# Two graph-attention layers, each followed by a routed mixture of experts

A Trainium2 kernel in raw Bass, and a series of changes to it. Each change is traced through the code, then its result is given.

The kernel takes 128 graphs in 32 groups of four through a software-pipelined `graph_layer`, in which sync loads groups, the tensor engine and scalar engine form the attention, vector computes residuals, statistics and routing, and gpsimd adds the reciprocal deviations and scatters rows to DRAM by expert. Sync then loads the sorted rows tile by tile: 155 tiles in the first mixture, and 160 tiles as 40 quads in the second. In the second mixture a quad passes through `xq`, `xnq`, the PSUM banks and `oq`, and gpsimd scatters it to the output. Every cross-engine order is an explicit semaphore count: `tile_in` for loads, `dst` and `scattered` for the sorted rows, and `stored` for the final rows and the reuse of `xq` and `oq`.

## The inputs

The reference program's inputs, by name, type and shape:

~~~text
x: float32 [128, 128, 128]
adj: int32 [128, 128]
L0_gnn_W: float32 [128, 128]
L0_gnn_a: float32 [256, 1]
L0_ffn_gamma: float32 [128]
L0_ffn_beta: float32 [128]
L0_ffn_Wr: float32 [128, 8]
L0_ffn_br: float32 [8]
L0_ffn_W1: float32 [8, 128, 256]
L0_ffn_b1: float32 [8, 256]
L0_ffn_W2: float32 [8, 256, 128]
L0_ffn_b2: float32 [8, 128]
L1_gnn_W: float32 [128, 128]
L1_gnn_a: float32 [256, 1]
L1_ffn_router_w: float32 [32, 128]
L1_ffn_router_b: float32 [32]
L1_ffn_W1: float32 [32, 128, 32]
L1_ffn_b1: float32 [32, 32]
L1_ffn_W2: float32 [32, 32, 128]
L1_ffn_b2: float32 [32, 128]
~~~

## The kernel

This version passes the check below. Parts that the changes do not touch are left out, as marked.

~~~python
from contextlib import ExitStack
import concourse.bass as bass
from concourse import mybir
F32 = mybir.dt.float32
BF16 = mybir.dt.bfloat16
I32 = mybir.dt.int32
U32 = mybir.dt.uint32
ALU = mybir.AluOpType
ACT = mybir.ActivationFunctionType
AX = mybir.AxisListType
P = 128
NGRAPH = 128
G = 4
T = G * P
NG = NGRAPH // G
NTOK = NGRAPH * P
E0, H0 = 8, 256
E1, H1 = 32, 32
EPS = 1e-5
SLOPE = (0.2, 0.01)
MASKED = -(2.0 ** 100)
REGION = NTOK + 2 * P
NB = (E0 * (E0 - 1) // 2, E1)
NTILE = (NTOK // P + NB[0] - 1, NTOK // P + NB[1])
QUADS = NTILE[1] // 4
SECOND = {i: i - 2 for i in range(3, QUADS + 2)}
SECOND[1] = 0
DUMMY = (NB[0] // 2 * REGION, NB[1] // 2 * REGION)
ROW = 132
WLO, WHI, RS, ID = 128, 129, 130, 131
RA = ROW
NOWHERE = 1 << 20
EW = H0 + 2
PW = 2 * EW
VW = H1 + 1 + P
XW = P + 1
TWOS = [(t, 2) for t in range(0, NTILE[0] - 1, 2)] + [(t, 1) for t in range(NTILE[0] // 2 * 2, NTILE[0])]
OF_TILE = [(j, t - a) for j, (a, k) in enumerate(TWOS) for t in range(a, a + k)]
NX, NS, ND = 7, 10, 4
APART = 6
def first_of_two(n):
    return 0 if n % NS < (n - APART) % NS else 1
BATCH = [[(2 * b, 2) for b in range(NG // 2)] for l in range(2)]
ORDER = [(l * NG + g, k) for l in range(2) for g, k in BATCH[l]]
OF_GROUP = {g + d: b for b, (g, k) in enumerate(ORDER) for d in range(k)}
LAST = {g + k - 1: b for b, (g, k) in enumerate(ORDER)}
def parts(b):
    g, k = ORDER[b]
    i = g % NG + k - 1 + 6
    if k < 4:
        return i, i, i, i + 1
    return (i, i + 1, i + 2, i + 3) if i < NG - 1 else (i, i + 1, i + 1, i + 2)
PART = [[{parts(b)[p]: b for b in range(len(ORDER)) if ORDER[b][0] // NG == l} for p in range(4)] for l in range(2)]
RB = 4 * G
LOGITS = (T - G * E0, T - G * E1)
def program(nc, x, adj, W_0, a_0, gamma, beta, Wr, br, W1_0, b1_0, W2_0, b2_0,
            W_1, a_1, rw, rb, W1_1, b1_1, W2_1, b2_1, out):
    with ExitStack() as ctx:
        def sb(name, shape, dt=F32):
            return ctx.enter_context(nc.sbuf_tensor(name, shape, dt))
        sems = {}
        def sem(name):
            if name not in sems:
                sems[name] = ctx.enter_context(nc.semaphore(name))
            return sems[name]
        def after(eng, name, n, per=1, k=None):
            if n >= 0:
                eng.wait_ge(sem(name), per * n + (per if k is None else k))
        bank = [ctx.enter_context(nc.psum_tensor(f"bank{i}", [P, T], F32)) for i in range(8)]
        TP, XP, HB, SM = bank[0], bank[1], bank[4], bank[7]
        SB, AB = bank[2:4], bank[5:7]
        xs0 = nc.dram_tensor("xs0", [DUMMY[0] + P, ROW], F32, kind="Internal").ap()
        xs1 = nc.dram_tensor("xs1", [DUMMY[1] + P, ROW], F32, kind="Internal").ap()
        xs = (xs0, xs1)
        x2d = nc.dram_tensor("x2d", [NTOK, XW], F32, kind="Internal").ap()
        wpd = nc.dram_tensor("wpd", [NB[0] * P, PW], F32, kind="Internal").ap()
# ... lines 77 to 186 left out
        with ExitStack() as early:
            def raw(name, shape, dt=F32):
                return early.enter_context(nc.sbuf_tensor(name, shape, dt))
# ... lines 190 to 194 left out
            w1g = raw("w1g", [P, E0 * H0])
            b2raw = raw("b2raw", [P, E0 * P])
            v1raw = raw("v1raw", [P, E1 * H1])
        NXI, NW, NO = 20, 6, 14
        with ExitStack() as first_mixture:
            def fm(name, shape):
                return first_mixture.enter_context(nc.sbuf_tensor(name, shape, F32))
            xi = [fm(f"xi{s}", [P, ROW]) for s in range(NXI)]
            wt = [fm(f"wt{s}", [P, PW]) for s in range(NW)]
            xn = [fm(f"xn{s}", [P, P]) for s in range(2)]
            xnT = [fm(f"xnT{s}", [P, P]) for s in range(2)]
            hT = [fm(f"hT{s}", [P, 4, P]) for s in range(2)]
            xr = [fm(f"xr{s}", [P, P]) for s in range(3)]
            ya = [fm(f"ya{s}", [P, P]) for s in range(2)]
            ob = fm("ob", [P, NO, XW])
            st2 = [fm(f"st2_{s}", [P, 6]) for s in range(2)]
            mv2 = [fm(f"mv2_{s}", [P, 2, 2]) for s in range(2)]
            ve2 = fm("ve2", [P, 2])
        TX = [bank[0][:, 0:P], bank[1][:, 0:P]]
        HID = [bank[2][:, :].rearrange("p (j s) -> p j s", j=4), bank[3][:, :].rearrange("p (j s) -> p j s", j=4)]
        YB = [bank[4][:, 0:2 * P], bank[5][:, 0:2 * P]]
        NXQ, NOQ, NVQ = 12, 8, 5
        xq = [sb(f"xq{s}", [P, G, ROW]) for s in range(NXQ)]
        xnq = sb("xnq", [P, G, P])
        xnqT = sb("xnqT", [P, T])
        vq = [sb(f"vq{s}", [P, G, H1 + 1]) for s in range(NVQ)]
        oq = [sb(f"oq{s}", [P, G, P]) for s in range(NOQ)]
        TQ, HQ, YQ = bank[0], bank[1:3], bank[3:5]
        def numbers(engine, ap, top):
            return nc.values_load_multi_w_load_instructions(
                ap, engines=[engine], min_val=0, max_val=top,
                skip_runtime_bounds_check_because="the table is made from counts of rows")[1]
        def column(engine, l, k, t, top):
            n = min(8, NTILE[l] - t)
            return numbers(engine, tab[l][2 * k + t // P:2 * k + t // P + 1, t % P:t % P + n], top)
        def rows_out(t):
            j = OF_TILE[t][0]
            return sem(f"x2_out{j % 8}"), 16 * sum(TWOS[a][1] for a in range(j % 8, j + 1, 8))
        vflat = vt[:, :, :].rearrange("p e c -> p (e c)")
        def g4(t):
            return t[:, :].rearrange("p (g f) -> p g f", g=G)
        block = ctx.enter_context(nc.Block())
        @block.sync
        def _(sp):
            def const(name, dst_, src):
                sp.dma_start(dst_, src).then_inc(sem(name), 16)
            def load(n):
                l, g = divmod(n, NG)
                after(sp, "x1", n - NX)
                sp.dma_start(xb[n % NX][:, :, 0:(P, XW)[l]], xg[l][g]).then_inc(sem(f"x_in{n % NX}"), 16)
            def fills(l, half):
                sp.wait_ge(sem("fill_row"), l + 1)
                for r in numbers(mybir.EngineType.SP, filli[l][0:1, 16 * half:min(16 * half + 16, NB[l])], DUMMY[l] - P):
                    sp.dma_start(xs[l][bass.ds(r, P), :], pad[:, :]).then_inc(sem(f"filled{l}"), 16)
            def scattered(l):
                for s in range(NS):
                    uses = sum(1 for n in range((l + 1) * NG) if n % NS == s)
                    sp.wait_ge(sem(f"scattered{s}"), 16 * G * uses)
                sp.wait_ge(sem(f"filled{l}"), 16 * (NB[l] + 1))
            load(0)
            const("graph_in", wraw[0][:, 0:P], W_0)
            const("graph_in", wraw[1][:, 0:P], W_1)
            for l, a in enumerate((a_0, a_1)):
                const("graph_in", arow[:, l, :, :], a.rearrange("(o k f) u -> o k (f u)", o=1, k=2).broadcast_to([P, 2, P]))
            const("adj_in", adj_i[:, :], adj)
            load(1)
            const("route_in", gcol[:, :], gamma.rearrange("(p u) -> p u", u=1))
            const("route_in", bcol[:, :], beta.rearrange("(p u) -> p u", u=1))
            const("route_in", wr_sb[:, :], Wr)
            const("route_in", brrow[:, :], br.rearrange("(u e) -> u e", u=1).broadcast_to([P, E0]))
            const("route_in", rw_row[:, :], rw)
            const("route_in", cl[1][:, :], rb.rearrange("(u e) -> u e", u=1).broadcast_to([P, E1]))
            const("w1_in", w1raw[:, :].rearrange("p (e h) -> p e h", e=E0), W1_0.rearrange("e d h -> d e h"))
            const("w1_in", b1row[:, :], b1_0.rearrange("e (c p) -> (e c) p", c=2))
            for n in range(2, NX):
                load(n)
            for c in range(2):
                const("w2_in", w2s[:, c * E0 * P:(c + 1) * E0 * P].rearrange("p (e d) -> p e d", e=E0),
                      W2_0[:, c * P:(c + 1) * P, :].rearrange("e p d -> p e d"))
            const("b2_in", b2raw[:, :], b2_0.rearrange("(u e) d -> u (e d)", u=1).broadcast_to([P, E0 * P]))
            const("v_in", v1raw[:, :].rearrange("p (e h) -> p e h", e=E1), W1_1.rearrange("e d h -> d e h"))
            sp.wait_ge(sem("vt_zero"), 1)
            const("v2_in", vt[0:H1, :, H1 + 1:VW], W2_1.rearrange("e h d -> h e d"))
            const("v2_in", vt[H1:H1 + 1, :, H1 + 1:VW], b2_1.rearrange("(u e) d -> u e d", u=1))
            sp.dma_start(vt[0:H1, :, H1], b1_1.rearrange("e h -> h e"), allow_slow_non_contiguous=True).then_inc(sem("v2_in"), 16)
            sp.wait_ge(sem("pad"), 2)
            for l in range(2):
                sp.dma_start(xs[l][DUMMY[l]:DUMMY[l] + P, :], pad[:, :]).then_inc(sem(f"filled{l}"), 16)
            pairs = [(a, b) for a in range(E0) for b in range(a + 1, E0)]
            for n in range(NX, NG):
                load(n)
                if n == NX + 1:
                    sp.wait_ge(sem("w1c"), 1)
                    sp.wait_ge(sem("spare"), 4)
                for k in range(max(2 * (n - NX - 1), 0), min(2 * (n - NX - 1) + 2, len(pairs))):
                    for h in range(2):
                        sp.dma_start(wpd[k * P:(k + 1) * P, h * EW:(h + 1) * EW],
                                     w1c[:, pairs[k][h], :]).then_inc(sem("wpd"), 16)
            fills(0, 0)
            scattered(0)
            sp.wait_ge(sem("wpd"), 16 * 2 * len(pairs))
            sp.wait_ge(sem("table"), 1)
            for t in range(NTILE[0]):
                if t >= NXI:
                    sp.wait_ge(*rows_out(t - NXI))
                if t % 8 == 0:
                    row = column(mybir.EngineType.SP, 0, 0, t, DUMMY[0])
                    wrow = column(mybir.EngineType.SP, 0, 1, t, (NB[0] - 1) * P)
                sp.dma_start(xi[t % NXI][:, :], xs0[bass.ds(row[t % 8], P), :]).then_inc(sem(f"tile_in{t % NXI}"), 16)
                after(sp, "gelu", t - NW)
                sp.dma_start(wt[t % NW][:, :], wpd[bass.ds(wrow[t % 8], P), :]).then_inc(sem(f"wt_in{t % NW}"), 16)
            for t in range(NTILE[0] - 15, NTILE[0], 2):
                sp.wait_ge(*rows_out(t))
            for n in range(NG, 2 * NG):
                load(n)
            fills(1, 0)
            scattered(1)
            sp.wait_ge(sem("table"), 2)
            for t in range(NTILE[1]):
                j, q = divmod(t, 4)
                if q == 0 and j >= NXQ:
                    sp.wait_ge(sem(f"stored{(j - NXQ) % NOQ}"), 16 * G * ((j - NXQ) // NOQ + 1))
                if t % 8 == 0:
                    row = column(mybir.EngineType.SP, 1, 0, t, DUMMY[1])
                sp.dma_start(xq[j % NXQ][:, q, :], xs1[bass.ds(row[t % 8], P), :]).then_inc(sem(f"tile_in{j % NXQ}"), 16)
            for s in range(NOQ):
                uses = sum(1 for j in range(QUADS) if j % NOQ == s)
                sp.wait_ge(sem(f"stored{s}"), 16 * G * uses)
        @block.gpsimd
        def _(pool):
            pool.memset(ident[:, :], 0.0).then_inc(sem("zeroed"), 1)
            pool.wait_ge(sem("zeroed"), 1)
            pool.affine_select(out=ident[:, :], in_=ident[:, :], compare_op=ALU.not_equal, fill=1.0, base=0,
                               pattern=[[-1, P]], channel_multiplier=1).then_inc(sem("ident"), 1)
            pool.memset(neghalf[:, :], -0.5)
            for h in range(2):
                pool.memset(eps[:, h, h * G:(h + 1) * G], EPS)
                pool.memset(eps[:, h, (1 - h) * G:(2 - h) * G], EPS * EPS / (1.0 + EPS))
            pool.memset(eps1[:, :], EPS).then_inc(sem("eps"), 1)
            def spreads(l, i):
                n = l * NG + i
                enters, leaves = l == 0 and i + 1 < NG, i >= 5
                h = first_of_two(n + 1)
                after(pool, "moments", n + 1)
                if enters:
                    after(pool, "xn_g", n + 1 - NS)
                if leaves:
                    m = n - 5
                    s = m % NS
                    if m >= NS:
                        pool.wait_ge(sem(f"scattered{s}"), 16 * G * (m // NS))
                after(pool, "rstd", n)
                own = slice(0, 2 * G) if enters and leaves else slice(h * G, (h + 1) * G) if enters else slice((1 - h) * G, (2 - h) * G)
                e = eps[:, h, own] if l == 0 else eps1[:, :]
                v = var[:, own] if l == 0 else mv[:, :, 1]
                pool.tensor_tensor(ve[:, own], v, e, ALU.add).then_inc(sem("var_eps"), 1)
                after(pool, "var_eps", n + 1)
                if enters and leaves:
                    low, high = sorted([(n + 1) % NS, s])
                    column_ = [RA, RS] if low != s else [RS, RA]
                    (whole, half, row) = staged[:, low:high + 1:high - low, :, RS].ap
                    lower = staged[:, low, :, column_[0]]
                    to = bass.AP(tensor=lower.tensor, offset=lower.offset,
                                 ap=[list(whole), [half[0] + column_[1] - column_[0], 2], list(row)])
                    pool.tensor_tensor(to, ve[:, :].rearrange("p (h g) -> p h g", h=2),
                                       neghalf[:, :].rearrange("p (h g) -> p h g", h=2), ALU.pow).then_inc(sem("rstd"), 1)
                else:
                    to = stag[(n + 1) % NS][:, :, RA] if enters else stag[s][:, :, RS]
                    pool.tensor_tensor(to, ve[:, own], neghalf[:, own], ALU.pow).then_inc(sem("rstd"), 1)
                if leaves:
                    pool.iota(stag[s][:, :, ID].bitcast(I32), pattern=[[P, G]], base=T * (i - 5),
                              channel_multiplier=1).then_inc(sem("ids"), 1)
            pool.wait_ge(sem("eps"), 1)
            spreads(0, -1)
            for e in range(E0):
                pool.memset(powers[:, e:e + 1], 2.0 ** (E0 - 1 - e))
# ... lines 371 to 380 left out
                               pattern=[[1, P]], channel_multiplier=-1)
            pool.wait_ge(sem("pad"), 1)
            pool.memset(pad[:, ID:ID + 1].bitcast(I32), NOWHERE).then_inc(sem("pad"), 1)
            pool.memset(vt[:, :, :], 0.0).then_inc(sem("vt_zero"), 1)
            def scatter(n, half):
                l, g = divmod(n, NG)
                s, b = n % NS, OF_GROUP[n]
                after(pool, "dst", b)
                after(pool, "ids", n)
                for q in (2 * half, 2 * half + 1):
                    c = (n - ORDER[b][0]) * G + q
                    pool.indirect_dma_start(out=xs[l], out_offset=bass.IndirectOffsetOnAxis(ap=dst[b % ND][:, c:c + 1], axis=0),
                                            in_=stag[s][:, q, 0:ROW], in_offset=None).then_inc(sem(f"scattered{s}"), 16)
            def graph_layer(l):
                leave = {}
                step = 0
                for g, k in BATCH[l]:
                    for d in range(k):
                        step = max(step + 1, parts(OF_GROUP[l * NG + g])[3])
                        leave[step] = g + d
                for i in range(max(leave) + 1):
                    if (0, 5)[l] <= i < NG + 5 - 2 * l:
                        spreads(l, i)
                    if l == 1 and NG + 2 <= i < NG + 4:
                        spreads(l, i + 1)
                    if l == 0 and i == 3:
                        pool.wait_ge(sem("b2_in"), 16)
                        pool.tensor_scalar(b2s[:, :], b2raw[:, :], -1.0, None, ALU.add).then_inc(sem("b2_less"), 1)
                    if i in leave:
                        scatter(l * NG + leave[i], 0)
                        scatter(l * NG + leave[i], 1)
            graph_layer(0)
            def rows_leave(j, half):
                a, k = TWOS[j]
                after(pool, "x2_rstd", j)
                for t in range(a + half, min(a + half + 1, a + k)):
                    pool.indirect_dma_start(out=x2d, out_offset=bass.IndirectOffsetOnAxis(ap=xi[t % NXI][:, ID:ID + 1].bitcast(U32), axis=0),
                                            in_=ob[:, t % NO, :], in_offset=None, bounds_check=NTOK - 1,
                                            oob_is_err=False).then_inc(sem(f"x2_out{j % 8}"), 16)
            for j in range(len(TWOS) + 1):
                if j < len(TWOS):
                    a, k = TWOS[j]
                    after(pool, "ob", a + k - 1)
                    after(pool, "x2_rstd", j - 1)
                    pool.tensor_tensor(ve2[:, 0:k], mv2[j % 2][:, 0:k, 1], eps[:, 0, 0:k], ALU.add).then_inc(sem("x2_ve"), 1)
                if j > 0:
                    rows_leave(j - 1, 0)
                if j < len(TWOS):
                    after(pool, "x2_ve", j)
                    pool.tensor_tensor(ob[:, a % NO:a % NO + k, P], ve2[:, 0:k], neghalf[:, 0:k], ALU.pow).then_inc(sem("x2_rstd"), 1)
# ... lines 431 to 433 left out
            for j in range(QUADS):
                after(pool, "oq", j)
                for q in range(4):
                    pool.indirect_dma_start(out=orow, out_offset=bass.IndirectOffsetOnAxis(
                        ap=xq[j % NXQ][:, q, ID:ID + 1].bitcast(U32), axis=0),
                        in_=oq[j % NOQ][:, q, :], in_offset=None, bounds_check=NTOK - 1,
                        oob_is_err=False).then_inc(sem(f"stored{j % NOQ}"), 16)
        @block.vector
        def _(dve):
            links = [0]
            def link(op):
                op.then_inc(sem("link"), 1)
                links[0] += 1
                dve.wait_ge(sem("link"), links[0])
            def settled():
                dve.wait_ge(sem("link"), links[0])
            def mark(op):
                op.then_inc(sem("link"), 1)
                links[0] += 1
                return op
            def stats(half, src):
                for q in range(G):
                    last = dve.bn_stats(st[:, half * G + q, :], src[:, q, 0:P])
                mark(last)
            def stats1(m):
                for q in range(G):
                    last = dve.bn_stats(st[:, q, :], stag[m % NS][:, q, 0:P])
                link(last)
                after(dve, "var_eps", m + APART - 1)
                for q in range(G):
                    last = dve.bn_aggr(mv[:, q, :], st[:, q, :])
                last.then_inc(sem("moments"), 1)
            def spread_parts(i):
                enters, leaves = i + 1 < NG, i >= 5
                h = first_of_two(i + 1)
                own = slice(0, 2 * G) if enters and leaves else slice(h * G, (h + 1) * G) if enters else slice((1 - h) * G, (2 - h) * G)
                def one():
                    settled()
                    mark(dve.tensor_tensor(dm[:, own], st[:, own, 1], st[:, own, 4], ALU.subtract))
                    mark(dve.tensor_tensor(sm[:, own], st[:, own, 2], st[:, own, 5], ALU.add))
                def two():
                    settled()
                    mark(dve.scalar_tensor_tensor(qm[:, own], dm[:, own], 0.25, dm[:, own], ALU.mult, ALU.mult))
                def three():
                    settled()
                    after(dve, "var_eps", i)
                    dve.scalar_tensor_tensor(var[:, own], sm[:, own], 1.0 / P, qm[:, own], ALU.mult, ALU.add).then_inc(sem("moments"), 1)
                return one, two, three
            dve.wait_ge(sem("x_in0"), 16)
            stats(first_of_two(0), xb[0])
# ... lines 484 to 517 left out
            def tables(part):
                if part == 1:
                    return numbers_ready()
                for s in range(2):
                    dve.memset(hqT[s][H1:H1 + 1, :], 1.0)
# ... lines 523 to 550 left out
            def weights(n, moments=()):
# ... lines 552 to 554 left out
                for q in range(G):
                    last = dve.scalar_tensor_tensor(pm[:, q, :], p1[:, q, :], 0.0, p2[:, q, :], ALU.max, ALU.max,
                                                    accum_out=rsum[:, q:q + 1])
                    if q == 3:
                        last.then_inc(sem("pm"), 1)
                    if q % 2 and moments:
                        moments[q // 2]()
                after(dve, "pm", n)
                dve.reciprocal(rinv[n % 3][:, :], rsum[:, :]).then_inc(sem("rinv"), 1)
            def residual(n):
                l = n // NG
                after(dve, "er", n)
                if n >= NS:
                    dve.wait_ge(sem(f"scattered{n % NS}"), 16 * G * (n // NS))
                to = stag[n % NS][:, :, 0:P]
                if l == 0:
                    link(dve.scalar_tensor_tensor(qq[:, :, :], ee[:, :, :], 1.0, xb[n % NX][:, :, 0:P], ALU.min, ALU.add))
                    dve.tensor_tensor(to, qq[:, :, :], rl[:, :, :], ALU.add).then_inc(sem("x1"), 1)
                else:
                    dve.tensor_tensor(to, xb[n % NX][:, :, 0:P], rl[:, :, :], ALU.add).then_inc(sem("x1"), 1)
            def scores(n):
                l = n // NG
                after(dve, "s_ps", n)
                after(dve, "exps", n - 1)
                link(dve.reduce_max(nmax[:, :], g4(SB[n % 2]), AX.X, negate=True))
                dve.scalar_tensor_tensor(nm[:, :], nmax[:, :], SLOPE[l], nmax[:, :], ALU.mult, ALU.min).then_inc(sem("nm"), 1)
            def ge3(t, k, E):
                return t[:, 0:k * G * E].rearrange("p (g e) -> p g e", e=E)
            def logits(n):
                E = (E0, E1)[n // NG]
                g, k = ORDER[OF_GROUP[n]]
                after(dve, "lg_ps", n)
                after(dve, "rstd", n + APART)
                o = (n - g) * G
                dve.tensor_tensor(ge3(lgb, k, E)[:, o:o + G, :], SM[:, LOGITS[n // NG]:LOGITS[n // NG] + G * E].rearrange("p (g e) -> p g e", g=G),
                                  stag[n % NS][:, :, RS:RS + 1].broadcast_to([P, G, E]), ALU.mult).then_inc(sem("lg"), 1)
            def wide(c, k, E):
                return c[:, 0:k * G].unsqueeze(2).broadcast_to([P, k * G, E])
            def rows(t, k, E):
                return t[:, 0:E].unsqueeze(1).broadcast_to([P, k * G, E])
            def best(src, k, E, r, m, key):
                a, c = ge3(la, k, E), ge3(lk, k, E)
                link(dve.reduce_max(m[:, 0:k * G], src, AX.X))
                link(dve.tensor_tensor(a, src, wide(m, k, E), ALU.is_ge))
                link(dve.tensor_tensor(c, a, rows(r, k, E), ALU.mult))
                link(dve.reduce_max(key[:, 0:k * G], c, AX.X))
            def first0(b, k):
                E = E0
                L = ge3(lg, k, E)
                link(dve.tensor_tensor(L, ge3(lgb, k, E), rows(cl[0], k, E), ALU.add))
                best(L, k, E, powers, ma, k1)
            def second0(b, k):
                E = E0
                L = ge3(lg, k, E)
                link(dve.tensor_tensor(ge3(la, k, E), rows(powers, k, E), wide(k1, k, E), ALU.is_equal))
                link(dve.scalar_tensor_tensor(L, ge3(la, k, E), -1e38, L, ALU.mult, ALU.add))
                best(L, k, E, powers, mb, k2)
            def pair0(b, k):
                w = k * G
                mark(dve.tensor_tensor(ka[:, 0:w], k1[:, 0:w], k2[:, 0:w], ALU.add))
                dve.tensor_tensor(sd[:, 0:w], k1[:, 0:w], k2[:, 0:w], ALU.is_gt)
                after(dve, "th", b - 1)
                mark(dve.tensor_tensor(hd[:, 0:w], ma[:, 0:w], mb[:, 0:w], ALU.subtract))
                settled()
                dve.scalar_tensor_tensor(hd[:, 0:w], sd[:, 0:w], 0.5, hd[:, 0:w], ALU.subtract, ALU.mult).then_inc(sem("hd"), 1)
                after(dve, "rank_ps", b - 1)
                dve.tensor_tensor(ge3(oh, k, NB[0]), rows(codes, k, NB[0]), wide(ka, k, NB[0]), ALU.is_equal).then_inc(sem("oh"), 1)
            def route1(b, k):
                E = E1
                link(dve.tensor_tensor(ge3(lg, k, E), ge3(lgb, k, E), rows(cl[1], k, E), ALU.add))
                best(ge3(lg, k, E), k, E, rev, ma, k1)
                after(dve, "rank_ps", b - 1)
                dve.tensor_tensor(ge3(oh, k, E), rows(rev, k, E), wide(k1, k, E), ALU.is_equal).then_inc(sem("oh"), 1)
            def places(b):
                g, k = ORDER[b]
                l, w = g // NG, k * G
                B = NB[l]
# ... lines 632 to 649 left out
                if b >= ND:
                    for m in range(ORDER[b - ND][0], sum(ORDER[b - ND])):
                        dve.wait_ge(sem(f"scattered{m % NS}"), 16 * G * (m // NS + 1))
                with nc.allow_low_precision(reason="row numbers are whole and below 2**24"):
                    dve.reduce_sum(dst[b % ND][:, 0:w], ge3(posoh, k, B), AX.X,
                                   apply_absolute_value=True).then_inc(sem("dst"), 1)
                after(dve, "base", b)
            def tile_table(l):
                B = NB[l]
                end = base[len(BATCH[0]) % 2 if l == 0 else len(ORDER) % 2][:, 0:B]
                f = first[l][:, :, :].rearrange("p a b -> p (a b)")
                s = sgn[:, :, :].rearrange("p a b -> p (a b)")[:, 0:B]
# ... lines 662 to 707 left out
            def graph_layer(l):
                at = 0 if l == 0 else len(BATCH[0])
                for i in range(NG + 8):
                    n = l * NG + i
                    moments = ()
                    if l == 0 and i < NG + 5:
                        if i + 1 < NG:
                            dve.wait_ge(sem(f"x_in{(n + 1) % NX}"), 16 * ((n + 1) // NX + 1))
                            stats(first_of_two(n + 1), xb[(n + 1) % NX])
                        moments = spread_parts(i)
                        moments[0]()
                    if l == 0 and i == 0:
                        for part in moments[1:]:
                            part()
# ... lines 722 to 724 left out
                    if i == 1:
                        scores(n - 1)
                        if l == 0:
# ... lines 728 to 730 left out
                            tables(1)
                    if l == 0 and 2 <= i <= 3:
                        routing_weights(i - 1)
                        expert_weights(i - 1)
# ... lines 735 to 768 left out
            def scaled(t):
                dve.wait_ge(sem(f"tile_in{t % NXI}"), 16 * (t // NXI + 1))
                after(dve, "xn_ps", t - 2)
                dve.tensor_scalar(xn[t % 2][:, :], xi[t % NXI][:, 0:P], xi[t % NXI][:, RS:RS + 1], None,
                                  ALU.mult).then_inc(sem("xn"), 1)
            experts = [[], []]
            def biased(t, h):
                if t % 8 == 0:
                    experts[h] = column(mybir.EngineType.DVE, 0, 2 + h, t, (E0 - 1) * P)
                if h == 1:
                    after(dve, "biased", 2 * t)
                to, x = xr[t % 3][:, :], xi[t % NXI]
                dve.scalar_tensor_tensor(to, b2s[:, bass.ds(experts[h][t % 8], P)], x[:, (WLO, WHI)[h]:(WLO, WHI)[h] + 1],
                                         x[:, 0:P] if h == 0 else to, ALU.mult, ALU.add).then_inc(sem("biased"), 1)
            scaled(0)
            dve.wait_ge(sem("b2_less"), 1)
            for i in range(NTILE[0] + 5):
                if i + 1 < NTILE[0]:
                    scaled(i + 1)
                if i < NTILE[0]:
                    t = i
                    after(dve, "xn_ps", t)
# ... lines 791 to 797 left out
                t = i - 4
                s = t % NXI
                if 0 <= t < NTILE[0]:
                    after(dve, "l2", t)
                    if t >= NO:
                        dve.wait_ge(*rows_out(t - NO))
                    after(dve, "biased", 2 * t + 1)
                    dve.scalar_tensor_tensor(ya[t % 2][:, :], YB[t % 2][:, 0:P], xi[s][:, WLO:WLO + 1], xr[t % 3][:, :],
                                             ALU.mult, ALU.add).then_inc(sem("ya"), 1)
                if 0 <= i - 3 < NTILE[0]:
                    biased(i - 3, 0)
                if 0 <= t < NTILE[0]:
                    after(dve, "ya", t)
                    dve.scalar_tensor_tensor(ob[:, t % NO, 0:P], YB[t % 2][:, P:2 * P], xi[s][:, WHI:WHI + 1], ya[t % 2][:, :],
                                             ALU.mult, ALU.add).then_inc(sem("l2_read"), 1)
                if 0 <= i - 3 < NTILE[0]:
                    biased(i - 3, 1)
                if i >= 5:
                    t = i - 5
                    j, q = OF_TILE[t]
                    if q == 0:
                        after(dve, "x2_ve", j - 2)
                    after(dve, "st2", t)
                    dve.bn_aggr(mv2[j % 2][:, q, :], st2[t % 2][:, :]).then_inc(sem("ob"), 1)
            graph_layer(1)
            for i in range(QUADS + 2):
                j = i
                if j < QUADS:
                    dve.wait_ge(sem(f"tile_in{j % NXQ}"), 16 * (len(range(j % NXQ, NTILE[0], NXI)) + 4 * (j // NXQ + 1)))
                    after(dve, "xq_ps", j - 1)
                    dve.tensor_tensor(xnq[:, :, :], xq[j % NXQ][:, :, 0:P],
                                      xq[j % NXQ][:, :, RS:RS + 1].broadcast_to([P, G, P]), ALU.mult).then_inc(sem("xnq"), 1)
                j = SECOND.get(i, -1)
                if j >= 0:
                    after(dve, "yq", j)
                    if j >= NOQ:
                        dve.wait_ge(sem(f"stored{j % NOQ}"), 16 * 4 * (j // NOQ))
                    dve.scalar_tensor_tensor(oq[j % NOQ][:, :, :], YQ[j % 2][:, :].rearrange("p (g f) -> p g f", g=G), 0.0, xq[j % NXQ][:, :, 0:P], ALU.max,
                                             ALU.add).then_inc(sem("oq"), 1)
        @block.scalar
        def _(act):
            act.wait_ge(sem("ident"), 1)
            act.activation(identb[:, :], ident[:, :], ACT.Copy).then_inc(sem("identb"), 1)
            def spare(k):
                after(act, "spare_ps", k)
                if k < 4:
                    act.activation(w1c[:, 2 * k:2 * k + 2, 0:H0], TP[:, :].rearrange("p (e h) -> p e h", e=2),
                                   ACT.Copy).then_inc(sem("spare"), 1)
                else:
                    act.wait_ge(sem("v2_in"), 16 * 3)
                    act.activation(vt[:, (k - 4) * 16:(k - 3) * 16, 0:H1], TP[:, :].rearrange("p (e h) -> p e h", e=16),
                                   ACT.Copy).then_inc(sem("spare"), 1)
            def graph_layer(l):
                for i in range(NG + 8):
                    n = l * NG + i
                    if 0 <= i - 1 < NG:
                        after(act, "tx_ps", n - 1)
                        after(act, "s_ps", n - 2)
                        act.activation(xT[:, :], TP[:, :], ACT.Copy).then_inc(sem("xT"), 1)
                    if l == 0 and i - 1 in PART[0][2]:
                        b = PART[0][2][i - 1]
                        after(act, "hd", b)
                        act.activation(th[:, 0:ORDER[b][1] * G], hd[:, 0:ORDER[b][1] * G], ACT.Tanh).then_inc(sem("th"), 1)
                    if 0 <= i - 2 < NG:
# ... lines 862 to 864 left out
                        S = g4(SB[m % 2])
# ... lines 866 to 868 left out
                        last.then_inc(sem("exps"), 1)
                    if l == 0 and 2 <= i < 8:
                        spare(i - 2)
                    if 0 <= i - 4 < NG:
# ... lines 873 to 904 left out
            def fills(l):
                act.wait_ge(sem("fill_row"), l + 1)
                for r in numbers(mybir.EngineType.Activation, filli[l][0:1, 16:NB[l]], DUMMY[l] - P):
                    act.dma_start(xs[l][bass.ds(r, P), :], pad[:, :]).then_inc(sem(f"filled{l}"), 16)
            graph_layer(0)
            fills(0)
            for t in range(NTILE[0]):
                after(act, "l1", t)
                after(act, "l2", t - 2)
# ... lines 914 to 921 left out
            def copies(j):
                if j % 2 == 0:
                    expert[:] = column(mybir.EngineType.Activation, 1, 1, 4 * j, (E1 - 1) * VW)
                after(act, "hq_ps", j - NVQ)
                after(act, "hqT", j - NVQ)
                for q in range(4):
                    last = act.activation(vq[j % NVQ][:, q, :], vflat[:, bass.ds(expert[4 * (j % 2) + q], H1 + 1)], ACT.Copy)
                last.then_inc(sem("vq"), 1)
            def inner(j):
                after(act, "hq_ps", j)
                after(act, "yq", j - 2)
                for q in range(4):
                    c = slice(q * P, (q + 1) * P)
                    last = act.activation(hqT[j % 2][0:H1, c], HQ[j % 2][0:H1, c], ACT.Relu, bias=vq[j % NVQ][0:H1, q, H1:H1 + 1])
                last.then_inc(sem("hqT"), 1)
            expert = []
# ... lines 938 to 951 left out
        def _(pe):
# ... lines 953 to 958 left out
            def routing_weights(part):
                if part == 0:
                    pe.wait_ge(sem("route_in"), 16 * 6)
                    pe.transpose(SM[:, 0:E1], rw_row[:, :], ident[0:E1, 0:E1]).then_inc(sem("rwT_ps"), 1)
                    return
                pe.wait_ge(sem("gk"), 1)
                pe.wait_ge(sem("rwT"), 1)
                pe.matmul(SM[:, 0:E0], cmat[:, :], wrg[:, :], start=True, stop=False, skip_group_check=True)
                pe.matmul(SM[:, E0:E0 + E1], cmat[:, :], rwT[:, :], start=False, stop=False, skip_group_check=True)
                pe.matmul(SM[:, E0 + E1:E0 + E1 + E0], bcol[:, 0:1].broadcast_to([P, P]), wr_sb[:, :], start=False, stop=True,
                          skip_group_check=True).then_inc(sem("wrc_ps"), 1)
            def first_bias(part):
                if part == 0:
                    pe.wait_ge(sem("w1_in"), 16 * 2)
                    pe.wait_ge(sem("bdiag"), 1)
                    for k in range(E0 * 2):
                        last = pe.matmul(AB[1][0:E0 * 2, 0:P], bdiag[:, k, :], w1raw[:, k * P:(k + 1) * P], start=(k == 0),
                                         stop=(k == E0 * 2 - 1))
                    last.then_inc(sem("b1_ps"), 1)
                else:
                    pe.wait_ge(sem("b1t"), 1)
                    pe.transpose(AB[1][:, P:P + E0 * 2], b1t[:, :], ident[0:E0 * 2, 0:E0 * 2]).then_inc(sem("b1_ps"), 1)
            def spare(k):
                if k < 4:
                    pe.wait_ge(sem("w1g"), 1)
                    pe.matmul(TP[:, :], cmat[:, :], w1g[:, k * T:(k + 1) * T], start=True, stop=True).then_inc(sem("spare_ps"), 1)
                else:
                    pe.wait_ge(sem("v_in"), 16)
                    pe.matmul(TP[:, :], cmat[:, :], v1raw[:, (k - 4) * T:(k - 3) * T], start=True,
                              stop=True).then_inc(sem("spare_ps"), 1)
            def turn(to, src, done):
                for q in range(G):
                    last = pe.transpose(to[:, q * P:(q + 1) * P], src[:, q, 0:P], ident[:, :])
                last.then_inc(sem(done), 1)
            def graph_layer(l):
                E = (E0, E1)[l]
                B = NB[l]
                for i in range(NG + 8):
                    n = l * NG + i
                    if 0 <= i - 1 < NG:
# ... lines 999 to 1008 left out
                        last.then_inc(sem("h_ps"), 1)
                        if l == 0 and 2 <= i < 8:
                            spare(i - 2)
                        after(pe, "exps", m - 2)
                        S = SB[m % 2]
# ... lines 1014 to 1036 left out
                    if i < NG:
                        after(pe, "xn_g", n)
                        after(pe, "xT", n - 1)
                        if l == 0 and 2 <= i < 8:
                            after(pe, "spare", i - 2)
                        turn(TP, xs_, "tx_ps")
                    if l == 0 and i in (1, 2):
                        routing_weights(i - 1)
                        first_bias(i - 1)
                    if 0 <= i - 5 < NG:
                        m = n - 5
                        after(pe, "x1T", m)
                        after(pe, "lg", m - 1)
                        after(pe, "ranks_read", max([b for r, b in PART[l][2].items() if r < i], default=l * len(BATCH[0]) - 1))
                        if m == 0:
                            pe.wait_ge(sem("wrc"), 1)
# ... lines 1053 to 1079 left out
            pe.wait_ge(sem("w2_in"), 16 * 2)
            for i in range(NTILE[0] + 3):
                if i < NTILE[0]:
                    t = i
                    after(pe, "xn", t)
                    after(pe, "xnT", t - 2)
                    pe.transpose(TX[t % 2], xn[t % 2][:, :], ident[:, :]).then_inc(sem("xn_ps"), 1)
                if 0 <= i - 1 < NTILE[0]:
                    t = i - 1
                    pe.wait_ge(sem(f"wt_in{t % NW}"), 16 * (t // NW + 1))
# ... lines 1090 to 1138 left out
_INS = ["x", "adj", "L0_gnn_W", "L0_gnn_a", "L0_ffn_gamma", "L0_ffn_beta", "L0_ffn_Wr", "L0_ffn_br", "L0_ffn_W1",
        "L0_ffn_b1", "L0_ffn_W2", "L0_ffn_b2", "L1_gnn_W", "L1_gnn_a", "L1_ffn_router_w", "L1_ffn_router_b",
        "L1_ffn_W1", "L1_ffn_b1", "L1_ffn_W2", "L1_ffn_b2"]
def kernel(**inputs):
# ... lines 1143 to 1147 left out
    for name in _INS:
        a = np.ascontiguousarray(inputs[name])
        arrays[f"in_{name}"] = a
        args.append(nc.dram_tensor(f"in_{name}", a.shape, mybir.dt.from_np(a.dtype), kind="ExternalInput").ap())
    o = nc.dram_tensor("out", [NGRAPH, P, P], F32, kind="ExternalOutput").ap()
# ... lines 1153 to 1156 left out
~~~

## The check

Each version is built for the chip and then run in the instruction-level simulator with its race detector on. The run must end, and the outputs must be finite and agree with the reference within bounds. A version can fail by a data race (a PSUM bank conflict among them), a semaphore race, a deadlock, NaN or inf, wrong values, a read of memory that it has not written, or a refusal by the build. The simulator fills memory that was never written with NaN and refuses most reads of bytes that still belong to an earlier tile.

## Change 1, to the kernel above

This one passes the check and is taken as given; some later changes start from it.

~~~diff
--- before.py
+++ after.py
@@ -399,10 +399,8 @@
                         step = max(step + 1, parts(OF_GROUP[l * NG + g])[3])
                         leave[step] = g + d
                 for i in range(max(leave) + 1):
-                    if (0, 5)[l] <= i < NG + 5 - 2 * l:
+                    if (0, 5)[l] <= i < NG + 5:
                         spreads(l, i)
-                    if l == 1 and NG + 2 <= i < NG + 4:
-                        spreads(l, i + 1)
                     if l == 0 and i == 3:
                         pool.wait_ge(sem("b2_in"), 16)
                         pool.tensor_scalar(b2s[:, :], b2raw[:, :], -1.0, None, ALU.add).then_inc(sem("b2_less"), 1)
~~~

## Change 2, on top of change 1

This one passes the check and is taken as given; a later change starts from it.

~~~diff
--- before.py
+++ after.py
@@ -251,6 +251,9 @@
                     uses = sum(1 for n in range((l + 1) * NG) if n % NS == s)
                     sp.wait_ge(sem(f"scattered{s}"), 16 * G * uses)
                 sp.wait_ge(sem(f"filled{l}"), 16 * (NB[l] + 1))
+            def landed(t):
+                j, q = divmod(t, 4)
+                sp.wait_ge(sem(f"tile_in{j % NXQ}"), 16 * (len(range(j % NXQ, NTILE[0], NXI)) + 4 * (j // NXQ) + q + 1))
             load(0)
             const("graph_in", wraw[0][:, 0:P], W_0)
             const("graph_in", wraw[1][:, 0:P], W_1)
~~~

## Change 3, on top of change 2

~~~diff
--- before.py
+++ after.py
@@ -319,6 +319,8 @@
                     sp.wait_ge(sem(f"stored{(j - NXQ) % NOQ}"), 16 * G * ((j - NXQ) // NOQ + 1))
                 if t % 8 == 0:
                     row = column(mybir.EngineType.SP, 1, 0, t, DUMMY[1])
+                if t >= 8:
+                    landed(t - 2)
                 sp.dma_start(xq[j % NXQ][:, q, :], xs1[bass.ds(row[t % 8], P), :]).then_inc(sem(f"tile_in{j % NXQ}"), 16)
             for s in range(NOQ):
                 uses = sum(1 for j in range(QUADS) if j % NOQ == s)
~~~

The change makes sync wait, from the ninth second-layer tile on, for the load of tile `t - 2` before it issues that of tile `t`. Two things are to be checked: whether each `tile_in{j % NXQ}` value that `landed` waits for can be reached only by the loads it names, and whether the added waits close no cycle with the `stored` waits.

All four loads of quad `j` add 16 each to `tile_in{j % NXQ}`. The first added wait comes at `t = 8`, where `landed(6)` has `j, q = 1, 2`. The first mixture left `len(range(1, 155, 20))` = 8 loads on `tile_in1`, a count of 128. The wait asks for 16 * (8 + 0 + 2 + 1) = 176, which is three more loads.

By then sync has issued tiles 4, 5, 6 and 7 to that semaphore and has waited for none of them. The Trainium skill's page "DMA: Bandwidth & Descriptors" says that completion is not FIFO per issuing engine. Tiles 4, 5 and 6 reach 176, and so do 5, 6 and 7, or 4, 5 and 7 with tile 6 still in flight. The value does not name its loads.

The load awaited was issued two iterations earlier, and the `stored` wait concerns quad `j - 12`, whose loads are all issued, so no cycle closes. On a chip the early pass would harm no data, since vector awaits all four loads and `stored` guards `xq`; the ambiguous wait is nevertheless a semaphore race.

Verdict: it fails with a semaphore race.

Result: the version failed with a semaphore race.

~~~text
SemaphoreRace: SP (I-33684) waits for semaphore $137 tile_in1 >= 176, which can be met by SP (I-3051) (incremented it to 144), SP (I-3056) (incremented it to 160), SP (I-3061) (incremented it to 176) and also by SP (I-3056) (incremented it to 160), SP (I-3061) (incremented it to 176), SP (I-3066) (incremented it to 192): on hardware the wait may pass after either.
~~~

## Change 4, on top of change 1

~~~diff
--- before.py
+++ after.py
@@ -213,7 +213,7 @@
         TX = [bank[0][:, 0:P], bank[1][:, 0:P]]
         HID = [bank[2][:, :].rearrange("p (j s) -> p j s", j=4), bank[3][:, :].rearrange("p (j s) -> p j s", j=4)]
         YB = [bank[4][:, 0:2 * P], bank[5][:, 0:2 * P]]
-        NXQ, NOQ, NVQ = 12, 8, 5
+        NXQ, NOQ, NVQ = 10, 8, 5
         xq = [sb(f"xq{s}", [P, G, ROW]) for s in range(NXQ)]
         xnq = sb("xnq", [P, G, P])
         xnqT = sb("xnqT", [P, T])
@@ -230,6 +230,10 @@
         def rows_out(t):
             j = OF_TILE[t][0]
             return sem(f"x2_out{j % 8}"), 16 * sum(TWOS[a][1] for a in range(j % 8, j + 1, 8))
+        def rows_in(t):
+            j, q = divmod(t, 4)
+            s = 2 * (j % NXQ) + q % 2
+            return sem(f"tile_in{s}"), 16 * (len(range(s, NTILE[0], NXI)) + 2 * (j // NXQ) + q // 2 + 1)
         vflat = vt[:, :, :].rearrange("p e c -> p (e c)")
         def g4(t):
             return t[:, :].rearrange("p (g f) -> p g f", g=G)
@@ -821,7 +825,8 @@
             for i in range(QUADS + 2):
                 j = i
                 if j < QUADS:
-                    dve.wait_ge(sem(f"tile_in{j % NXQ}"), 16 * (len(range(j % NXQ, NTILE[0], NXI)) + 4 * (j // NXQ + 1)))
+                    dve.wait_ge(*rows_in(4 * j + 2))
+                    dve.wait_ge(*rows_in(4 * j + 3))
                     after(dve, "xq_ps", j - 1)
                     dve.tensor_tensor(xnq[:, :, :], xq[j % NXQ][:, :, 0:P],
                                       xq[j % NXQ][:, :, RS:RS + 1].broadcast_to([P, G, P]), ALU.mult).then_inc(sem("xnq"), 1)
~~~

The change cuts the `xq` buffers to ten and makes vector wait on two semaphores per quad, named by a new `rows_in`. Two things are to be checked: whether a slot of `xq` is reloaded only after the `stored` count that frees it, and whether sync's second-layer loads increment the `tile_in` semaphores that `rows_in` names up to the values awaited.

With `NXQ` at ten, sync waits before quad 10 for `stored0` at 64, the four output scatters of quad 0. Quad 8 shares that semaphore, but its `oq` is written only after vector's own wait for `stored0` at 64, so its scatters cannot supply the count. The slot is protected.

Sync's load still ends in `.then_inc(sem(f"tile_in{j % NXQ}"), 16)`, so all four rows of quad 0 go to `tile_in0`. The first mixture left 8 loads there, a count of 128. Vector's first wait, `rows_in(2)`, has s = 0 and value 16 * (8 + 0 + 1 + 1) = 160, which is two loads, while four may be in flight and can take the count to 192. Any two satisfy it. `rows_in(3)` then looks at `tile_in1`, which quad 1 increments, so nothing awaits the other rows of quad 0 and the multiply into `xnq` can read rows that have not landed.

A second fault lies behind this one: quad 5 waits on `tile_in10` for 160, but loads now reach only `tile_in0` to `tile_in9`, so it stays at 128. Quad 0 is met first, as a semaphore race.

Verdict: it fails with a semaphore race.

Result: the version failed with a semaphore race.

~~~text
SemaphoreRace: DVE (I-15928) waits for semaphore $135 tile_in0 >= 160, which can be met by SP (I-3031) (incremented it to 144), SP (I-3036) (incremented it to 160) and also by SP (I-3041) (incremented it to 176), SP (I-3046) (incremented it to 192): on hardware the wait may pass after either.
~~~

## Change 5, on top of change 1

~~~diff
--- before.py
+++ after.py
@@ -213,7 +213,7 @@
         TX = [bank[0][:, 0:P], bank[1][:, 0:P]]
         HID = [bank[2][:, :].rearrange("p (j s) -> p j s", j=4), bank[3][:, :].rearrange("p (j s) -> p j s", j=4)]
         YB = [bank[4][:, 0:2 * P], bank[5][:, 0:2 * P]]
-        NXQ, NOQ, NVQ = 12, 8, 5
+        NXQ, NOQ, NVQ = 10, 8, 5
         xq = [sb(f"xq{s}", [P, G, ROW]) for s in range(NXQ)]
         xnq = sb("xnq", [P, G, P])
         xnqT = sb("xnqT", [P, T])
@@ -230,6 +230,10 @@
         def rows_out(t):
             j = OF_TILE[t][0]
             return sem(f"x2_out{j % 8}"), 16 * sum(TWOS[a][1] for a in range(j % 8, j + 1, 8))
+        def rows_in(t):
+            j, q = divmod(t, 4)
+            s = 2 * (j % NXQ) + q % 2
+            return sem(f"tile_in{s}"), 16 * (len(range(s, NTILE[0], NXI)) + 2 * (j // NXQ) + q // 2 + 1)
         vflat = vt[:, :, :].rearrange("p e c -> p (e c)")
         def g4(t):
             return t[:, :].rearrange("p (g f) -> p g f", g=G)
@@ -316,7 +320,9 @@
                     sp.wait_ge(sem(f"stored{(j - NXQ) % NOQ}"), 16 * G * ((j - NXQ) // NOQ + 1))
                 if t % 8 == 0:
                     row = column(mybir.EngineType.SP, 1, 0, t, DUMMY[1])
-                sp.dma_start(xq[j % NXQ][:, q, :], xs1[bass.ds(row[t % 8], P), :]).then_inc(sem(f"tile_in{j % NXQ}"), 16)
+                if t >= 8:
+                    sp.wait_ge(*rows_in(t - 2))
+                sp.dma_start(xq[j % NXQ][:, q, :], xs1[bass.ds(row[t % 8], P), :]).then_inc(rows_in(t)[0], 16)
             for s in range(NOQ):
                 uses = sum(1 for j in range(QUADS) if j % NOQ == s)
                 sp.wait_ge(sem(f"stored{s}"), 16 * G * uses)
@@ -821,7 +827,8 @@
             for i in range(QUADS + 2):
                 j = i
                 if j < QUADS:
-                    dve.wait_ge(sem(f"tile_in{j % NXQ}"), 16 * (len(range(j % NXQ, NTILE[0], NXI)) + 4 * (j // NXQ + 1)))
+                    dve.wait_ge(*rows_in(4 * j + 2))
+                    dve.wait_ge(*rows_in(4 * j + 3))
                     after(dve, "xq_ps", j - 1)
                     dve.tensor_tensor(xnq[:, :, :], xq[j % NXQ][:, :, 0:P],
                                       xq[j % NXQ][:, :, RS:RS + 1].broadcast_to([P, G, P]), ALU.mult).then_inc(sem("xnq"), 1)
~~~

The change cuts `xq` to ten buffers, spreads each quad's loads over two `tile_in` semaphores through `rows_in`, and makes sync wait for tile `t - 2` before issuing tile `t`. Two things are to be checked: whether each value from `rows_in` counts every earlier load on its semaphore and no other in flight, and whether the `stored` waits still protect each reused `xq` slot.

The loads now increment `rows_in(t)[0]`, so tiles q = 0 and 2 of a quad share `tile_in{2 * (j % 10)}` and q = 1 and 3 share the next one, twenty semaphores in all. The value adds the first mixture's 7 or 8 loads, two per earlier quad on that semaphore, and `q // 2 + 1`. At `t = 8`, `rows_in(6)` asks `tile_in2` for 16 * (8 + 0 + 1 + 1) = 160, and of the second-layer tiles issued by then only 4 and 6 add to its 128, so both are needed. When `t - 2` has q = 0 or 1, its partner on the semaphore is tile `t`, not yet issued. Vector's two waits per quad likewise need both loads of each pair.

The next user of a semaphore is quad `j + 10`. Sync issues it after `stored{j % NOQ}` shows quad `j` written out, which follows vector's waits for quad `j`'s loads. Quad `j + 8` shares that `stored` semaphore, but vector fills its `oq` only after quad `j`'s count. Quad `j` leaves vector at iteration `j + 2` or sooner, needing loads no later than quad `j + 2`, so ten slots close no cycle.

Verdict: it passes the check.

Result: the version passed the check.
